# A change to a kernel

A Trainium2 kernel in raw Bass. Each change is traced through the code before it is run; then its result is given, and at the end why.

## The inputs

The reference program's inputs, by name, type and shape:

~~~text
L0_attn_hidden_states: float32 [4, 1024, 256]
L0_attn_w_q: float32 [64, 256]
L0_attn_w_k: float32 [64, 256]
L0_attn_w_v: float32 [64, 256]
L0_attn_w_o: float32 [256, 64]
L0_attn_gate: float32 [1]
L0_attn_memory: float32 [64, 64]
L0_attn_memory_norm: float32 [64]
L0_ffn_gate_w: float32 [2, 256]
L0_ffn_w1: float32 [2, 256, 1024]
L0_ffn_b1: float32 [2, 1024]
L0_ffn_w2: float32 [2, 1024, 256]
L0_ffn_b2: float32 [2, 256]
L0_ffn_sw1: float32 [256, 1024]
L0_ffn_sb1: float32 [1024]
L0_ffn_sw2: float32 [1024, 256]
L0_ffn_sb2: float32 [256]
L0_c: float32 [4, 256]
L0_wmod: float32 [256, 1536]
L1_attn_W_qkv: float32 [256, 768]
L1_attn_b_qkv: float32 [768]
L1_attn_W_out: float32 [256, 256]
L1_attn_b_out: float32 [256]
L1_ffn_router_w: float32 [256, 16]
L1_ffn_router_b: float32 [16]
L1_ffn_w_gate: float32 [16, 256, 352]
L1_ffn_w_up: float32 [16, 256, 352]
L1_ffn_w_down: float32 [16, 352, 256]
L1_ffn_sw_gate: float32 [256, 352]
L1_ffn_sw_up: float32 [256, 352]
L1_ffn_sw_down: float32 [352, 256]
L1_c: float32 [4, 256]
L1_wmod: float32 [256, 1536]
~~~

## The kernel

This version passes the check below. Parts that the changes do not touch are left out, as marked.

~~~python
from contextlib import ExitStack
import concourse.bass as bass
from concourse import mybir
F32 = mybir.dt.float32
F32R = mybir.dt.float32r
BF16 = mybir.dt.bfloat16
U32 = mybir.dt.uint32
ALU = mybir.AluOpType
ACT = mybir.ActivationFunctionType
AX = mybir.AxisListType
P = 128
B, S, D = 4, 1024, 256
# ... lines 13 to 15 left out
NT = B * NC
DM = 64
# ... lines 18 to 23 left out
HC = 5
E1, F1 = 16, 352
CAP = 640
SLOTS = E1 * CAP
ROW = D + 2
# ... lines 29 to 31 left out
class Steps:
    def __init__(self, names):
        self.names = names if isinstance(names, list) else names.split()
    def __call__(self, c, name):
        return c * len(self.names) + self.names.index(name) + 1
def reach(eng, sem, count):
    if not isinstance(count, int) or count > 0:
        eng.wait_ge(sem, count)
def apart(eng, sem, count, seen):
    if isinstance(count, int):
# ... lines 42 to 45 left out
def build(nc, a, out, stop=9):
    ctx = ExitStack()
    with ctx:
        def sb(name, shape, dt=F32, c=None):
# ... lines 50 to 52 left out
        X = ctx.enter_context(nc.psum_tensor("X", [P, 4, 512], F32))
        Y = ctx.enter_context(nc.psum_tensor("Y", [P, 4, 512], F32))
        dram = {
            "rows": nc.dram_tensor("expert_rows", [SLOTS, ROW], F32).ap(),
            "moe": nc.dram_tensor("moe_sum", [B * S, D], F32).ap(),
            "xres": nc.dram_tensor("x_residual", [B * S, D], F32).ap(),
# ... lines 59 to 65 left out
        k["scb"] = sb("scb", [P, 2, B, T2])
        k["mhalf"] = sb("mhalf", [P, B])
# ... lines 68 to 77 left out
        k["gbrow"] = sb("gbrow", [P, B, D])
# ... lines 79 to 120 left out
def setup(nc, sb, sem, a, k, w, X, Y, dram):
    with ExitStack() as s:
# ... lines 123 to 125 left out
        wm = t("wm", [P, T2, 6 * D])
# ... lines 127 to 130 left out
        sign = t("sign", [P, B * D])
        garow = t("garow", [DM, B, D])
        x_in, small_in, wm_in = (sem(n, s) for n in ("x_in", "small_in", "wm_in"))
        pool_did, act_did, vec_did, pe_did = (sem(n, s) for n in ("setup_pool", "setup_act", "setup_vec", "setup_pe"))
        V = Steps(["ones", "gwdiff", "gwd", "b2a", "b2b", "scale1", "gbge", "gbsign", "gbabs", "gb", "gbb",
                   "nsum", "flag", "den", "g", "gflag", "omg", "coef",
                   "gage", "gasign", "gaabs", "ga", "wog"])
        A = Steps(["silu", "b1", "b2", "gw", "eg", "qkT", "vT", "woT", "mod"])
        G = Steps("mhalf ident0 ident causal0 causal")
        T = Steps("wT mod garow")
        block = s.enter_context(nc.Block())
        @block.sync
        def _(sp):
            sp.dma_start(wm[:], a["L0_wmod"].rearrange("(t p) n -> p t n", p=P)).then_inc(wm_in, 16)
# ... lines 145 to 147 left out
        def _(pool):
            pool.memset(k["mhalf"][:], -0.5).then_inc(pool_did, 1)
# ... lines 150 to 158 left out
        def _(act):
# ... lines 160 to 179 left out
            nc.scalar.activation(k["scb"][:], X[:, 3, 30:46].rearrange("p (l b t) -> p l b t", l=2, b=B), ACT.Silu).then_inc(act_did, 1)
            nc.scalar.copy(w["b1"][:], X[:, 3, 0:24].rearrange("p (e h) -> p e h", e=3)).then_inc(act_did, 1)
            nc.scalar.copy(b2[:], X[:, 3, 24:30].rearrange("p (e t) -> p e t", e=3)).then_inc(act_did, 1)
            nc.scalar.copy(gw[:], X[:, 3, 46:50].rearrange("p (e t) -> p e t", e=2)).then_inc(act_did, 1)
            nc.scalar.activation(gv[:, 0:1], gcol[:], ACT.Exp, scale=-1.0).then_inc(act_did, 1)
            nc.scalar.copy(w["wqkT"][:], X[:, 0, 0:2 * P].rearrange("p (t n) -> p t n", t=T2)).then_inc(act_did, 1)
            nc.scalar.copy(w["wvT"][:], X[:, 1, 0:2 * DM].rearrange("p (t n) -> p t n", t=T2)).then_inc(act_did, 1)
            nc.scalar.copy(woT[:], X[0:DM, 2, 0:D]).then_inc(act_did, 1)
            act.wait_ge(pe_did, T(0, "mod"))
            nc.scalar.copy(k["mod"][:], X[:, 3, 64:112].rearrange("p (j t b) -> p j t b", j=6, t=T2)).then_inc(act_did, 1)
        @block.tensor
        def _(pe):
# ... lines 192 to 201 left out
            mod_columns(pe, X[:, 3, 64:112], wm, k["scb"][:, 0], range(12)).then_inc(pe_did, 1)
            mod_rows(pe, Y, wm, k["scb"][:, 0], 2, DM).then_inc(pe_did, 1)
        @block.vector
        def _(v):
# ... lines 206 to 212 left out
            v.tensor_tensor(b2s[:], b2[:, 1], b2[:, 2], ALU.add).then_inc(vec_did, 1)
            v.wait_ge(vec_did, V(0, "b2a"))
            v.tensor_tensor(b2s[:], b2s[:], b2[:, 0], ALU.add).then_inc(vec_did, 1)
            v.wait_ge(act_did, A(0, "mod"))
            mod = k["mod"]
            v.tensor_scalar(mod[:, 1:5:3], mod[:, 1:5:3], 1.0, None, ALU.add).then_inc(vec_did, 1)
            gate(v, vec_did, V, ("gbge", "gbsign", "gbabs", "gb"), mod[:, 5].rearrange("p t b -> p (t b)"),
                 mod[:, 2].rearrange("p t b -> p (t b)"), sign[:, 0:8])
            v.wait_ge(vec_did, V(0, "gb"))
# ... lines 222 to 227 left out
            v.tensor_scalar(gv[:, 2:3], gv[:, 0:1], 1.0, None, ALU.add).then_inc(vec_did, 1)
# ... lines 229 to 232 left out
            v.tensor_scalar(gv[:, 3:4], gv[:, 2:3], -1.0, 1.0, ALU.mult, ALU.add).then_inc(vec_did, 1)
# ... lines 234 to 236 left out
            v.wait_ge(pe_did, T(0, "garow"))
            gate(v, vec_did, V, ("gage", "gasign", "gaabs", "ga"), Y[0:DM, 0:2].rearrange("p a n -> p (a n)"),
                 garow[:].rearrange("p b d -> p (b d)"), sign[0:DM, :])
            v.wait_ge(vec_did, V(0, "ga"))
            v.wait_ge(act_did, A(0, "woT"))
            v.tensor_tensor(w["wog"][:], garow[:], woT[:].unsqueeze(1).to_broadcast([DM, B, D]), ALU.mult).then_inc(vec_did, 1)
# ... lines 243 to 246 left out
def mod_columns(pe, o, wm, scb, tiles):
    for i, jt in enumerate(tiles):
        for t_ in range(T2):
            ins = pe.matmul(o[:, i * B:(i + 1) * B], wm[:, t_, jt * P:(jt + 1) * P], scb[:, :, t_],
                            start=t_ == 0, stop=t_ == T2 - 1)
    return ins
def mod_rows(pe, Y, wm, scb, j, m):
    for b in range(B):
        for t_ in range(T2):
            ins = pe.matmul(Y[0:m, b // 2, (b % 2) * D:(b % 2 + 1) * D], scb[:, b, t_:t_ + 1].to_broadcast([P, m]),
                            wm[:, t_, j * D:(j + 1) * D], start=t_ == 0, stop=t_ == T2 - 1)
    return ins
def gate(v, done, V, steps, src, dst, sign):
    v.tensor_scalar(sign, src, 0.0, None, ALU.is_ge).then_inc(done, 1)
    v.wait_ge(done, V(0, steps[0]))
    v.tensor_scalar(sign, sign, 2.0, -1.0, ALU.mult, ALU.add).then_inc(done, 1)
    v.wait_ge(done, V(0, steps[1]))
    v.tensor_tensor(dst, src, sign, ALU.mult).then_inc(done, 1)
    v.wait_ge(done, V(0, steps[2]))
    v.scalar_tensor_tensor(out=dst, in0=dst, scalar=0.25, in1=sign, op0=ALU.max, op1=ALU.mult).then_inc(done, 1)
LN_VEC = "stats aggr eps sq sqv half rstd xn".split()
LN_POOL = ["pow"]
# ... lines 269 to 276 left out
def norm_stats(v, ln, done, V, c, x):
    apart(v, done, V(c - 1, "xn"), ln.seen)
# ... lines 279 to 286 left out
    v.tensor_scalar(ln.ve[:], ln.mv[:, :, 1], LN_EPS, None, ALU.add).then_inc(done, 1)
def norm_vector(v, ln, done, V, c, x, xn, pool, pow_count, free, free_count):
# ... lines 289 to 293 left out
    v.tensor_scalar(ln.q[:], ln.q[:], -0.5, 1.5, ALU.mult, ALU.add).then_inc(done, 1)
# ... lines 295 to 298 left out
    for b in range(B):
        ins = v.tensor_scalar(xn[:, b, :], x[:, b, c, 0:D], ln.mv[:, b, 0:1], ln.y[:, b:b + 1], ALU.subtract, ALU.mult)
    ins.then_inc(done, 1)
def norm_pool(pool, ln, done, mhalf, vec, vec_count):
    pool.wait_ge(vec, vec_count)
    pool.tensor_tensor(ln.y[:], ln.ve[:], mhalf[:], ALU.pow).then_inc(done, 1)
# ... lines 305 to 319 left out
def layer0(nc, sb, sem, a, k, w, X, Y, dram):
    with ExitStack() as s:
        t = lambda n, shape, dt=F32: sb(n, shape, dt, s)
        x, mod, ident = k["x"], k["mod"], k["ident"]
        lna, lnf = Norm(sb, sem, s, "lna"), Norm(sb, sem, s, "lnf")
        xn = t("xn", [P, B, D])
# ... lines 326 to 349 left out
        IV, IA, IT = Steps(LN_VEC + "mask0 mask1 hi lo".split()), Steps("h"), Steps("xT gate")
# ... lines 351 to 374 left out
        def pipeline(eng, start, turn, end):
            start()
            turn(0, True, False)
            with eng.Fori(1, NC - 1) as c:
# ... lines 379 to 382 left out
        def _(sp):
            sp.dma_start(y[:], a["L1_wmod"].rearrange("(t p) n -> p t n", p=P)[:, :, 0:2 * D]).then_inc(mod1_in, 16)
            for i, (src, _, _) in enumerate(parts):
# ... lines 386 to 393 left out
            sp.dma_start(dram["rows"].rearrange("(p q) (i r) -> p (q i) r", p=P, i=2),
# ... lines 395 to 397 left out
        def _(pool):
# ... lines 399 to 408 left out
            def start():
# ... lines 410 to 412 left out
                norm_pool(pool, lna, ap, k["mhalf"], av, AV(0, "eps"))
                for i in range(NW):
                    if i == 10:
                        norm_pool(pool, lnf, ip, k["mhalf"], iv, IV(0, "eps"))
                    split(i)
            def turn(c, ahead, behind):
                mask(c)
                if ahead:
                    norm_pool(pool, lna, ap, k["mhalf"], av, AV(c + 1, "eps"))
                mask_rest(c)
                if ahead:
                    norm_pool(pool, lnf, ip, k["mhalf"], iv, IV(c + 1, "eps"))
            pipeline(pool, start, turn, lambda: None)
        @block.scalar
        def _(act):
# ... lines 428 to 430 left out
            def attn_sigma(c):
# ... lines 432 to 439 left out
                act.copy(vaug[:, :, 0:DM], X[:, 0, 0:B * DM].rearrange("p (b d) -> p b d", b=B)).then_inc(aa, 1)
            def attn_comb(c):
                act.wait_ge(at, AT(c, "combT"))
                act.copy(cT[:], X[0:DM, 2]).then_inc(aa, 1)
# ... lines 444 to 446 left out
            def hidden(c, i):
# ... lines 448 to 453 left out
                act.copy(hidh[:, i % 3], hid[:, i % 2]).then_inc(fa, 1)
# ... lines 455 to 461 left out
            def start():
                def split(i0, i1):
                    for i in range(i0, i1):
                        act.wait_ge(whole[i % 3], 16 * (i // 3 + 1))
                        act.copy(parts[i][1], raws[i]).then_inc(high, 1)
                act.wait_ge(mod1_t, 1)
                m4 = Y[:, 3, 0:4 * B].rearrange("p (j t b) -> p j t b", j=2, t=T2)
                act.copy(k["mod1"][:, 0], m4[:, 0]).then_inc(mod1_a, 1)
                act.add(k["mod1"][:, 1], m4[:, 1], 1.0).then_inc(mod1_a, 1)
# ... lines 471 to 494 left out
        def _(v):
# ... lines 496 to 500 left out
            def attn_stats(c):
                norm_stats(v, lna, av, AV, c, x)
            def attn_norm(c):
                norm_vector(v, lna, av, AV, c, x, xn, ap, AP(c, "pow"), it, IT(c - 1, "xT"))
            def attn_sigma(c):
                v.wait_ge(aa, AA(c, "exp"))
                v.tensor_tensor(sg[:], ex[:], sg[:], ALU.add).then_inc(av, 1)
# ... lines 508 to 513 left out
            def attn_weights(c):
                v.wait_ge(at, AT(c, "state"))
                v.wait_ge(init, 3)
                v.tensor_tensor(state[:], state[:], X[0:DM, 1, 0:B * (DM + 1)].rearrange("p (b d) -> p b d", b=B), ALU.add).then_inc(av, 1)
# ... lines 518 to 523 left out
            def attn_combine(c):
# ... lines 525 to 528 left out
                v.tensor_tensor(comb[:], comb[:], memn[:], ALU.add).then_inc(av, 1)
            def attn_add(c):
                v.wait_ge(at, AT(c, "out"))
                v.tensor_tensor(x[:, :, c, 0:D], x[:, :, c, 0:D], X2.rearrange("p (b d) -> p b d", b=B), ALU.add).then_inc(av, 1)
# ... lines 533 to 535 left out
            def input_norm(c):
                norm_vector(v, lnf, iv, IV, c, x, xn, ip, IP(c, "pow"), at, AT(c, "xT"))
            def input_masks(c):
                v.wait_ge(it, IT(c, "gate"))
# ... lines 540 to 542 left out
            def inputs(c):
                v.wait_ge(ia, IA(c, "h"))
                if isinstance(c, int) and c == 0:
# ... lines 546 to 553 left out
            def result(c):
                v.wait_ge(rt, RES(c, "done"))
                v.tensor_tensor(x[:, :, c, 0:D], x[:, :, c, 0:D], X2.rearrange("p (b d) -> p b d", b=B), ALU.add).then_inc(rv, 1)
# ... lines 557 to 590 left out
        def _(pe):
# ... lines 592 to 594 left out
            def attn_in(c):
                pe.wait_ge(av, AV(c, "xn"))
                reach(pe, rv, RES(c - 2, "done"))
                transpose_chunk(pe, X, xn, ident).then_inc(at, 1)
# ... lines 599 to 640 left out
            def inputs_in(c):
                pe.wait_ge(iv, IV(c, "xn"))
                pe.wait_ge(av, AV(c, "x"))
                transpose_chunk(pe, X, xn, ident).then_inc(it, 1)
            def gate(c):
                pe.wait_ge(ia, IA(c, "h"))
                for t_ in range(T2):
                    ins = pe.matmul(X[:, 2], w["gwd"][:, t_, :], hF[:, t_, :], start=t_ == 0, stop=t_ == T2 - 1)
                ins.then_inc(it, 1)
# ... lines 650 to 666 left out
            def down(c, i):
                e, h = divmod(i, HT0)
                pe.wait_ge(low, step(c, i))
                if i == 0:
                    reach(pe, ra, RES(c - 1, "done"))
                    if isinstance(c, int) and c == 0:
# ... lines 673 to 684 left out
            def start():
                pe.wait_ge(mod1_in, 16)
                mod_columns(pe, Y[:, 3, 0:4 * B], y, k["scb"][:, 1], range(4)).then_inc(mod1_t, 1)
                for part in (attn_in, attn_qkv, attn_scores, attn_values, attn_turn, attn_out, inputs_in, gate):
                    part(0)
            def turn(c, ahead, behind):
                for i in range(NSTEP):
# ... lines 692 to 714 left out
                    if ahead and i == 21:
                        gate(c + 1)
# ... lines 717 to 721 left out
def layer1_weights(nc, sb, s):
# ... lines 723 to 727 left out
    w["bog"] = sb("bog1", [P, B, D], F32, s)
    w["cb"], w["sb"] = sb("cbrow", [P, B, D], F32, s), sb("sbrow", [P, B, D], F32, s)
# ... lines 730 to 733 left out
def layer1_attention(nc, sb, sem, a, k, w, X, Y, dram, shared):
    with ExitStack() as s:
        t = lambda n, shape, dt=F32: sb(n, shape, dt, s)
        x, mod, ident, hm, par = k["x"], k["mod1"], k["ident"], w["hm"], w["par"]
        lna, lnf = Norm(sb, sem, s, "ln1a"), Norm(sb, sem, s, "ln1f")
        R = 4 * B
        xn, xnf = t("xn1", [P, B, D]), t("xnf", [P, B, D])
        hT = t("b_hT", [P, T2, B, HC * P])
# ... lines 742 to 757 left out
        ov, oa, ot = (sem(n, s) for n in ("output_vec", "output_act", "output_pe"))
        nv, np_, na, nt = (sem(n, s) for n in ("norm_vec", "norm_pool", "norm_act", "norm_pe"))
        fv, fp, fa, ft = (sem(n, s) for n in ("route_vec", "route_pool", "route_act", "route_pe"))
        stored = sem("stream_stored", s)
        wm = t("wm1", [P, T2, 4 * D])
        qkv, wout, bout = t("qkv_raw", [P, T2, 3 * D]), t("wout_raw", [P, T2, D]), t("bout_raw", [P, D])
        sign, garow = t("sign1", [P, B * D]), t("garow1", [P, B, D])
        loads, loads2 = sem("loads1", s), sem("loads1_more", s)
        wa, wv, wt = (sem(n, s) for n in ("weights1_act", "weights1_vec", "weights1_pe"))
        WV = Steps("lo hm par0 par1 gage gasign gaabs ga wog bog gbge gbsign gbabs gb")
        WA, WT_ = Steps("hi sb cb"), Steps("ga gb sb cb")
        seen_v, seen_p = (sem(f"win_seen_{e}", s) for e in ("vec", "pool"))
        NV, NP, NA, NT_ = Steps(LN_VEC), Steps(LN_POOL), Steps("h"), Steps("xT")
        SV, SP = Steps("win0 win1 qk"), Steps("bias")
        SA, ST = Steps("win0 win1 pairs vT"), Steps("qk scores vT")
        PV, PA = Steps("even scores max sub sum recip prob pair0 pair1 pairsT attT"), Steps("exp diag")
        OV, OA, OT = Steps("zT z x"), Steps("zpairs"), Steps("z out")
        FV = Steps(LN_VEC + "scale h logits top topi kept".split())
        FP = Steps(LN_POOL + ["gate", "x"])
        FA, FT_ = Steps("hT keep"), Steps("hT logits")
# ... lines 778 to 783 stand in the diff
            turn(2, True, True, True, True)
            with eng.Fori(3, NC - 1) as c:
                turn(c, True, True, True, True)
            turn(NC - 1, True, True, True, False)
            turn(NC, False, True, True, False)
            turn(NC + 1, False, False, True, False)
        @block.sync
        def _(sp):
            first = (
                (qkv[:], a["L1_attn_W_qkv"].rearrange("(t p) n -> p t n", p=P)),
                (wm[:], a["L1_wmod"].rearrange("(t p) n -> p t n", p=P)[:, :, 2 * D:6 * D]),
            )
            then = (
                (w["bqk"][:], a["L1_attn_b_qkv"][0:2 * D].partition_broadcast(P)),
                (w["bv"][:, 0:1], a["L1_attn_b_qkv"][2 * D:2 * D + P].rearrange("(p o) -> p o", o=1)),
# ... lines 799 to 804 left out
            for dst, src in first:
                sp.dma_start(dst, src).then_inc(loads, 16)
            for dst, src in then:
                sp.dma_start(dst, src).then_inc(loads2, 16)
            sp.dma_start(shared["raw"][:, 0], a["L1_ffn_sw_gate"].rearrange("(t p) n -> p t n", p=P)).then_inc(shared["loads"], 16)
            sp.dma_start(shared["raw"][:, 1], a["L1_ffn_sw_up"].rearrange("(t p) n -> p t n", p=P)).then_inc(shared["loads"], 16)
            sp.dma_start(shared["rawd"][:, 0:2], a["L1_ffn_sw_down"][0:2 * P].rearrange("(t p) n -> p t n", p=P)).then_inc(shared["loads"], 16)
            sp.dma_start(shared["rawd"][0:F1 - 2 * P, 2], a["L1_ffn_sw_down"][2 * P:F1]).then_inc(shared["loads"], 16)
            def store(c):
                sp.wait_ge(fp, FP(c, "x"))
                sp.dma_start(dram["xres"].rearrange("(b c p) d -> p b c d", b=B, p=P)[:, :, c, :], xp[:]).then_inc(stored, 16)
            store(0)
            with sp.Fori(1, NC) as c:
                store(c)
# ... lines 819 to 829 stand in the diff
                norm_pool(pool, lnf, fp, k["mhalf"], fv, FV(c, "eps"))
                pool.wait_ge(fv, FV(c, "h"))
                reach(pool, stored, 16 * c)
                pool.tensor_tensor(xp[:], h[:], k["gbrow"][:], ALU.mult).then_inc(fp, 1)
# ... lines 834 to 839 stand in the diff
                    route(c - 2)
            pipeline(pool, turn)
        @block.scalar
        def _(act):
            def norm(c):
                act.wait_ge(nt, NT_(c, "xT"))
                for b in range(B):
                    for t_ in range(T2):
                        ins = act.activation(hT[:, t_, b, bass.ds(c * P, P)], Y[:, t_, b * P:(b + 1) * P], ACT.Identity,
                                             bias=mod[:, 0, t_, b:b + 1], scale=mod[:, 1, t_, b:b + 1])
                ins.then_inc(na, 1)
# ... lines 851 to 859 stand in the diff
                    act.copy(win[:, 0, :, :, i * WIN:(i + 1) * WIN].rearrange("p t b n -> p (t b) n"),
                             hT[:].rearrange("p t b n -> p (t b) n")[:, :, bass.ds(c * WIN + first, WIN)]).then_inc(sa, 1)
            def pairs(c):
                act.wait_ge(st, ST(c, "scores"))
                reach(act, pv, PV(c - 1, "scores"))
                for q in range(4):
                    part = slice(32 * q, 32 * q + 32)
                    ins = act.copy(raw[part], X[part].rearrange("p b (r n) -> p (b r) n", n=P)[:, :, part])
                ins.then_inc(sa, 1)
            def values(c):
                act.wait_ge(st, ST(c, "vT"))
                reach(act, ot, OT(c - 1, "z"))
                for g in range(T2):
                    ins = act.activation(vT[:, g].rearrange("p b i n -> p (b i n)"), X[:, g], ACT.Identity, bias=w["bv"][:, g:g + 1])
                ins.then_inc(sa, 1)
# ... lines 875 to 879 left out
                reach(act, ot, OT(c - 1, "z"))
                for h in range(8):
                    ins = act.mul(abd[:, :, h, :], attT[:], hm[:, h:h + 1])
                ins.then_inc(pa, 1)
            def split(c):
                act.wait_ge(ot, OT(c, "z"))
                reach(act, ov, OV(c - 1, "zT"))
                for i in range(2):
                    ins = act.mul(zp[:, :, i, :], Y[:, 2:4].rearrange("p a (r d) -> p (a r) d", d=HD), par[:, i:i + 1])
                ins.then_inc(oa, 1)
            def keep(c):
                act.wait_ge(fp, FP(c, "x"))
                act.copy(x[:, :, c, 0:D], h[:]).then_inc(fa, 1)
            def routed(c):
# ... lines 894 to 919 stand in the diff
            def norm(c):
                norm_stats(v, lna, nv, NV, c, x)
                norm_vector(v, lna, nv, NV, c, x, xn, np_, NP(c, "pow"), nt, NT_(c - 1, "xT"))
# ... lines 923 to 931 stand in the diff
                    cols = slice(i * WIN, (i + 1) * WIN)
                    hi, lo = (win[:, j, :, :, cols].rearrange("p t b n -> p (t b) n") for j in range(2))
                    v.tensor_tensor(lo, hT[:].rearrange("p t b n -> p (t b) n")[:, :, bass.ds(c * WIN + first, WIN)],
                                    hi.bitcast(F32), ALU.subtract).then_inc(sv, 1)
            def projections(c):
                v.wait_ge(st, ST(c, "qk"))
                v.tensor_tensor(qk[:], X[:], w["bqk"][:].unsqueeze(1).to_broadcast([P, B, 2 * D]), ALU.add).then_inc(sv, 1)
            def less_max(c):
                v.wait_ge(sa, SA(c, "pairs"))
                v.tensor_scalar(sc[:], raw[:, :, 0:HD], par[:, 0:1], None, ALU.mult).then_inc(pv, 1)
                v.wait_ge(pv, PV(c, "even"))
                v.scalar_tensor_tensor(out=sc[:], in0=raw[:, :, HD:2 * HD], scalar=par[:, 1:2], in1=sc[:], op0=ALU.mult, op1=ALU.add).then_inc(pv, 1)
                v.wait_ge(pv, PV(c, "scores"))
                v.reduce_max(mx[:], sc[:], AX.X).then_inc(pv, 1)
                v.wait_ge(pv, PV(c, "max"))
                v.tensor_tensor(sc[:], sc[:], mx[:].unsqueeze(2).to_broadcast([P, R, HD]), ALU.subtract).then_inc(pv, 1)
            def softmax(c):
# ... lines 949 to 961 left out
                v.tensor_tensor(attT[:], prT[:, :, 0, :], prT[:, :, 1, :], ALU.add).then_inc(pv, 1)
            def turned(c):
                v.wait_ge(oa, OA(c, "zpairs"))
                v.transpose(zT[:].rearrange("p r i d -> p (r i d)"), zp[:].rearrange("p r i d -> p (r i d)")).then_inc(ov, 1)
                v.wait_ge(ov, OV(c, "zT"))
                reach(v, ot, OT(c - 1, "out"))
                four = lambda i: zT[:, :, i, :].rearrange("p (r q) d -> p r q d", q=WIN // HD)
                v.tensor_tensor(z[:].rearrange("p b g (w d q) -> p (b g w) q d", w=2, d=HD), four(0), four(1), ALU.add).then_inc(ov, 1)
            def add(c):
                v.wait_ge(ot, OT(c, "out"))
                apart(v, sp_, SP(c, "bias"), seen_v)
                v.tensor_tensor(x[:, :, c, 0:D], x[:, :, c, 0:D], bd(Y2), ALU.add).then_inc(ov, 1)
            def stats(c):
                apart(v, ov, OV(c, "x"), lnf.seen)
# ... lines 976 to 981 stand in the diff
                v.wait_ge(fv, FV(c, "scale"))
                v.tensor_tensor(h[:], h[:], w["sb"][:], ALU.add).then_inc(fv, 1)
            def logits(c):
                v.wait_ge(ft, FT_(c, "logits"))
                reach(v, fv, FV(c - 1, "kept"))
                v.tensor_tensor(lg[:], Y[:, 2, 0:B * E1].rearrange("p (b e) -> p b e", b=B),
                                w["rb"][:].unsqueeze(1).to_broadcast([P, B, E1]), ALU.add).then_inc(fv, 1)
            def largest(c):
                apart(v, fv, FV(c, "logits"), seen_v)
                for b in range(B):
                    ins = v.max(top[:, b, :], lg[:, b, :])
                ins.then_inc(fv, 1)
                apart(v, fv, FV(c, "top"), seen_v)
                for b in range(B):
                    ins = v.max_index(topi[:, b, :], top[:, b, :], lg[:, b, :])
                ins.then_inc(fv, 1)
                v.tensor_copy(k["logits"][:, :, c, :], lg[:])
                v.tensor_copy(k["top"][:, :, c, :], top[:, :, 0:2])
                v.wait_ge(fv, FV(c, "topi"))
                v.tensor_copy(k["topi"][:, :, c, :], topi[:, :, 0:2]).then_inc(fv, 1)
            window(0)
            v.reduce_sum(hm[:], ident[:].rearrange("p (h d) -> p h d", d=HD), AX.X).then_inc(wv, 1)
            pairs = hm[:].rearrange("p (q r) -> p r q", r=2)
            v.wait_ge(wv, WV(0, "hm"))
            for i in range(2):
# ... lines 1007 to 1040 stand in the diff
            bs = [slice(b * P, (b + 1) * P) for b in range(B)]
            def norm(c):
                pe.wait_ge(nv, NV(c, "xn"))
# ... lines 1044 to 1061 stand in the diff
                        ins = product3(pe, X[:, b], win[:, 0, t_, b, :], win[:, 1, t_, b, :],
                                       w["qkvh"][:, t_, 0:2 * D], w["qkvl"][:, t_, 0:2 * D], t_ == 0, t_ == T2 - 1)
                ins.then_inc(st, 1)
            def scores(c):
                pe.wait_ge(sv, SV(c, "qk"))
                for b in range(B):
                    for wi in range(2):
                        part = slice(WIN * (1 - wi), WIN * (2 - wi))
                        for g in range(T2):
                            r = 2 * (b % 2) + g
                            ins = pe.matmul(X[:, 2 * wi + b // 2, r * P:(r + 1) * P], qk[part, b, g * P:(g + 1) * P],
                                            qk[part, b, D + g * P:D + (g + 1) * P], start=True, stop=True)
                ins.then_inc(st, 1)
            def values(c):
                pe.wait_ge(sa, SA(c, "pairs"))
                for g in range(T2):
                    for t_ in range(T2):
                        cols = slice(2 * D + g * P, 2 * D + (g + 1) * P)
                        ins = product3(pe, X[:, g], w["qkvh"][:, t_, cols], w["qkvl"][:, t_, cols],
                                       win[:, 0, t_], win[:, 1, t_], t_ == 0, t_ == T2 - 1)
                ins.then_inc(st, 1)
            def weigh(c):
                pe.wait_ge(pa, PA(c, "diag"))
                if isinstance(c, int) and c == 0:
                    pe.wait_ge(wa, WA(0, "cb"))
                reach(pe, fv, FV(c - 2, "logits"))
                pe.wait_ge(sa, SA(c, "vT"))
                Y23 = Y[:, 2:4].rearrange("p a n -> p (a n)")
                for b in range(B):
                    for g in range(T2):
                        for wi in range(2):
                            n = ((b * T2 + g) * 2 + wi) * WIN
                            r = 2 * (B * wi + b) + g
                            ins = pe.matmul(Y23[:, n:n + WIN], abd[:, r].rearrange("p h d -> p (h d)"), vT[:, g, b, 1 - wi, :],
                                            start=True, stop=True)
# ... lines 1097 to 1102 stand in the diff
                        ins = pe.matmul(Y2[:, b * D:(b + 1) * D], z[:, b, g, :], w["wog"][:, b, g, :], start=g == 0, stop=g == T2 - 1)
                ins.then_inc(ot, 1)
            def turn_in(c, after):
                if after:
                    pe.wait_ge(oa, OA(c + 1, "zpairs"))
                pe.wait_ge(fv, FV(c, "h"))
                transpose_chunk(pe, Y[:, 2:4], h, ident).then_inc(ft, 1)
            def logits(c):
                pe.wait_ge(fa, FA(c, "hT"))
                for b in range(B):
                    for t_ in range(T2):
                        ins = pe.matmul(Y[:, 2, b * E1:(b + 1) * E1], hfT[:, t_, bs[b]], w["rw"][:, t_, :], start=t_ == 0, stop=t_ == T2 - 1)
                ins.then_inc(ft, 1)
# ... lines 1116 to 1131 stand in the diff
class Unit:
    def __init__(self, pair, q):
        self.pair, self.q = pair, q
        self.u = 2 * pair + q
    def next(self):
        return Unit(self.pair + self.q, 1 - self.q)
    def last(self):
        return Unit(self.pair - 1 + self.q, 1 - self.q)
class Swiglu:
    PRE_A, PRE_V, PRE_T = ["hin0", "hin1"], ["hin0", "hin1"], ["turn0", "turn1"]
    MAIN_A = [f"{n}{f}" for f in range(3) for n in ("silu", "hi")]
    MAIN_V = [f"{n}{f}" for f in range(3) for n in ("mul", "lo")]
    MAIN_T = [f"{n}{f}" for f in range(3) for n in ("gate", "up")]
    def __init__(self, nc, sb, sem, s, name, X, Y, ident, tiles, halves, units):
        self.X, self.Y, self.ident, self.tiles, self.halves, self.units = X, Y, ident, tiles, halves, units
# ... lines 1147 to 1158 left out
    def run(self, turn, first, end):
        first(Unit(0, 0))
        turn(Unit(0, 0), True, False)
        turn(Unit(0, 1), True, True)
        with self.eng.Fori(1, self.units // 2 - 1) as i:
# ... lines 1164 to 1168 left out
    def turn_in(self, pe, un, t, rows):
# ... lines 1170 to 1174 left out
        for j in range(self.tiles):
            ins = pe.transpose(Y2[:, j * P:(j + 1) * P], rows[:, j, t * P:(t + 1) * P], self.ident[:])
        ins.then_inc(self.pre_t, 1)
    def gate_up(self, pe, un, f, wg, wu):
# ... lines 1179 to 1181 left out
        for base, wt, name in ((0, wg, "gate"), (2, wu, "up")):
            if name == "gate":
# ... lines 1184 to 1191 left out
            for hf, (n0, n) in enumerate(self.halves):
                for t in range(T2):
                    ins = product3(pe, self.X[0:m, base + hf, 0:n], wt[0][:, t, f0:f0 + m], wt[1][:, t, f0:f0 + m],
                                   self.hin[:, un.q, 0, t, n0:n0 + n], self.hin[:, un.q, 1, t, n0:n0 + n], t == 0, t == T2 - 1)
            ins.then_inc(self.main_t, 1)
    def down(self, pe, un, wd):
        pe.wait_ge(self.main_v, self.MV(un.u, "lo2"))
        for j in range(self.tiles):
# ... lines 1200 to 1203 left out
            for f, (_, m) in enumerate(FT):
                rows = slice(j * P, (j + 1) * P)
                ins = product3(pe, self.Y[:, 2 + j % 2, 0:D], self.acth[0:m, un.q, f, rows], self.actl[0:m, un.q, f, rows],
                               wd[0][0:m, f, :], wd[1][0:m, f, :], f == 0, f == 2)
            ins.then_inc(self.down_t, 1)
    def hin_hi(self, act, un, t):
# ... lines 1210 to 1212 left out
        act.copy(self.hin[:, un.q, 0, t, :], self.Y[:, 0:2].rearrange("p a n -> p (a n)")[:, 0:n]).then_inc(self.pre_a, 1)
# ... lines 1214 to 1218 left out
    def silu(self, act, un, f):
        m = FT[f][1]
        act.wait_ge(self.main_t, self.MT(un.u, f"gate{f}"))
# ... lines 1222 to 1225 left out
        act.copy(self.acth[0:m, un.q, f, :], self.act[0:m, f, :]).then_inc(self.main_a, 1)
    def take_down(self, act, un, scale=None, free=None):
        for j in range(self.tiles):
# ... lines 1229 to 1231 left out
            if scale is None:
                ins = act.copy(self.out[:, un.q, j, :], self.Y[:, 2 + j % 2, 0:D])
# ... lines 1234 to 1249 left out
def expert_inputs(sb, sem, s):
    return {
        "raw": sb("ew_raw", [P, 2, 2, T2, F1], F32, s), "rawd": sb("ew_rawd", [P, 2, 3, D], F32, s),
        "rows": sb("ew_rows", [P, 2, CAP // P, ROW], F32, s),
        "weights_in": [sem(f"ew_weights{q}", s) for q in range(2)], "rows_in": [sem(f"ew_rows{q}", s) for q in range(2)],
    }
def load_expert_weights(sp, a, pre, un):
    q = un.q
    e_of = lambda name: a[name][un.u] if isinstance(un.u, int) else a[name][bass.ds(un.u, 1)].rearrange("o k n -> (o k) n")
# ... lines 1259 to 1266 left out
def load_expert_rows(sp, dram, pre, un):
    sp.dma_start(pre["rows"][:, un.q], dram["rows"][bass.ds(un.u * CAP, CAP)].rearrange("(j p) r -> p j r", p=P)).then_inc(pre["rows_in"][un.q], 16)
def shared_and_routing(nc, sb, sem, a, k, X, Y, dram, shared, pre):
    with ExitStack() as s:
# ... lines 1271 to 1277 left out
        rows = t("sw_rows", [P, 2, 4, D])
# ... lines 1279 to 1287 left out
        keep, tot, incl = t("keep", [P, E1, NT]), t("tot", [P, E1, NT]), t("incl", [P, E1, NT])
        before = t("before", [P, NT, E1])
# ... lines 1290 to 1305 left out
        def _(sp):
            def load(un):
                reach(sp, sw.pre_t, sw.PT(un.u - 2, "turn1"))
                sp.dma_start(rows[:, un.q], tiles[:, bass.ds(4 * un.u, 4), 0:D]).then_inc(rows_in[un.q], 16)
            def first(un):
# ... lines 1311 to 1314 left out
            def turn(un, after, before_):
                if after and before_:
                    load(un.next())
                if before_:
# ... lines 1319 to 1323 left out
            sw.run(turn, first, store)
# ... lines 1325 to 1331 left out
        def _(pool):
# ... lines 1333 to 1339 left out
            for kk in range(NK):
# ... lines 1341 to 1344 left out
                for tt in range(NT):
                    pool.indirect_dma_start(dram["rows"], bass.IndirectOffsetOnAxis(slot[:, kk, tt:tt + 1], 0), tiles[:, tt, :], None,
# ... lines 1347 to 1350 left out
        def _(act):
            act.wait_ge(loads, 16 * 4)
            for i, (dst, src) in enumerate(((wg[0][:], raw[:, 0]), (wu[0][:], raw[:, 1]), (wd[0][:, 0:2], rawd[:, 0:2]),
                                            (wd[0][0:F1 - 2 * P, 2], rawd[0:F1 - 2 * P, 2]))):
                act.copy(dst, src).then_inc(wts_a, 1)
            def first(un):
# ... lines 1357 to 1362 left out
                act.copy(tri[:], trif[:]).then_inc(rt_a, 1)
                act.activation(onesb[:], trif[:], ACT.Identity, bias=1.0, scale=0.0).then_inc(rt_a, 1)
            def turn(un, after, before_):
# ... lines 1366 to 1368 left out
                if before_:
# ... lines 1370 to 1377 left out
            sw.run(turn, first, down)
        def did(ins):
            ins.then_inc(rt_v, 1)
        def route_pairs(v):
# ... lines 1382 to 1392 left out
            did(v.tensor_tensor(cnt[:].rearrange("p (t e) -> p t e", e=E1), one_hot[:, 0], one_hot[:, 1], ALU.add))
            did(v.memset(keep[:], 1.0))
            v.wait_ge(rt_v, RV(0, "keep1"))
            did(v.memset(keep[:, :, 0:1], 0.0))
        def route_tiles_before(v):
# ... lines 1398 to 1400 left out
            flat = lambda ap: ap.rearrange("p e t -> p (e t)")
            did(v.tensor_tensor_scan(flat(incl[:]), flat(keep[:]), flat(tot[:]), 0.0, ALU.mult, ALU.add))
# ... lines 1403 to 1405 left out
            did(v.tensor_tensor(before[:], Y[:, 2, 0:NT * E1].rearrange("p (t e) -> p t e", e=E1), incl[:].rearrange("p e t -> p t e"), ALU.add))
# ... lines 1407 to 1415 left out
        def route_weights(v):
# ... lines 1417 to 1423 left out
            did(v.scalar_tensor_tensor(out=val[:, 0], in0=z[:], scalar=1e-9, in1=e2[:], op0=ALU.add, op1=ALU.add))
# ... lines 1425 to 1432 left out
            did(v.scalar_tensor_tensor(out=slotf[:], in0=ti[:], scalar=float(CAP), in1=pos[:], op0=ALU.mult, op1=ALU.add))
            v.wait_ge(rt_v, RV(0, "slotf"))
            did(v.tensor_scalar(pos[:], inside[:], -float(4 * SLOTS), float(4 * SLOTS), ALU.mult, ALU.add))
            v.wait_ge(rt_v, RV(0, "over"))
            did(v.tensor_tensor(slot[:], slotf[:], pos[:], ALU.add))
# ... lines 1438 to 1442 left out
        def _(v):
            for i, (lo, src, hi) in enumerate(((wg[1][:], raw[:, 0], wg[0][:]), (wu[1][:], raw[:, 1], wu[0][:]),
# ... lines 1445 to 1448 left out
            def first(un):
# ... lines 1450 to 1452 left out
            def turn(un, after, before_):
                routing = isinstance(un.u, int) and un.u == 0
# ... lines 1455 to 1468 left out
            sw.run(turn, first, lambda un: None)
        @block.tensor
        def _(pe):
# ... lines 1472 to 1477 left out
            def turn_in(un, t_):
                pe.wait_ge(rows_in[un.q], 16 * (un.pair + 1))
                sw.turn_in(pe, un, t_, rows[:, un.q])
            def first(un):
                for t_ in range(T2):
                    turn_in(un, t_)
            def turn(un, after, before_):
# ... lines 1485 to 1487 left out
                if before_:
                    if isinstance(un.u, int) and un.u == 1:
# ... lines 1490 to 1498 left out
            sw.run(turn, first, lambda un: sw.down(pe, un, wd))
def experts(nc, sb, sem, a, k, X, Y, dram, pre):
    with ExitStack() as s:
        t = lambda n, shape, dt=F32: sb(n, shape, dt, s)
        NTE = CAP // P
        sw = Swiglu(nc, sb, sem, s, "expert", X, Y, k["ident"], NTE, [(0, CAP // 2), (CAP // 2, CAP // 2)], E1)
        raw, rawd, rows, weights_in, rows_in = (pre[n] for n in ("raw", "rawd", "rows", "weights_in", "rows_in"))
        wgu = [t(f"ew_{n}", [P, 2, 2, T2, F1], F32R) for n in ("h", "l")]
        wdn = [t(f"ew_d{n}", [P, 2, 3, D], F32R) for n in ("h", "l")]
        wt = t("ew_weight", [P, 2, NTE])
# ... lines 1509 to 1517 left out
        def _(sp):
            def load(un):
                if isinstance(un.u, int) and un.u < 2:
# ... lines 1521 to 1535 left out
        def _(pool):
            def add(un):
                reach(pool, added[1 - un.q], 16 * NTE * (un.pair + un.q))
                pool.wait_ge(meta, ME(un.u, "idx"))
                for j in range(NTE):
                    apart(pool, sw.down_a, sw.DN(un.u, f"tile{j}"), seen)
                    pool.indirect_dma_start(dram["moe"], bass.IndirectOffsetOnAxis(idx[:, un.q, j:j + 1], 0), sw.out[:, un.q, j, :], None,
                                            compute_op=ALU.add,
                                            bounds_check=B * S - 1, oob_is_err=False).then_inc(added[un.q], 16)
# ... lines 1545 to 1557 left out
            def first(un):
                split_in(un)
                split_out(un)
            def turn(un, after, before):
                if before:
                    add(un.last())
# ... lines 1564 to 1567 left out
            sw.run(turn, first, add)
# ... lines 1569 to 1571 left out
        def _(act):
            def split(un):
                act.wait_ge(weights_in[un.q], 64 * (un.pair + 1))
                reach(act, sw.main_t, sw.MT(un.u - 2, "up2"))
                act.copy(wgu[0][:, un.q], raw[:, un.q]).then_inc(high, 1)
            def first(un):
# ... lines 1578 to 1592 left out
            def down(un):
                sw.take_down(act, un, wt[:, un.q], (added[un.q], 16 * NTE * un.pair))
            sw.eng = act
            sw.run(turn, first, down)
        @block.vector
        def _(v):
            def tokens(un):
# ... lines 1600 to 1602 left out
                v.tensor_copy(wt[:, q], rows[:, q, :, D]).then_inc(meta, 1)
                v.tensor_scalar(none[:, q], rows[:, q, :, D + 1], 0.0, float(4 * SLOTS), ALU.is_equal, ALU.mult).then_inc(meta, 1)
                v.wait_ge(meta, ME(un.u, "none"))
                reach(v, added[q], 16 * NTE * un.pair)
                v.scalar_tensor_tensor(out=idx[:, q], in0=rows[:, q, :, D + 1], scalar=-1.0, in1=none[:, q], op0=ALU.add, op1=ALU.add).then_inc(meta, 1)
            def first(un):
# ... lines 1609 to 1622 left out
            sw.run(turn, first, lambda un: None)
        @block.tensor
        def _(pe):
# ... lines 1626 to 1628 left out
            def turn_in(un, t_):
                pe.wait_ge(rows_in[un.q], 16 * (un.pair + 1))
                sw.turn_in(pe, un, t_, rows[:, un.q])
            def first(un):
# ... lines 1633 to 1649 left out
            sw.run(turn, first, down)
def final(nc, sb, sem, k, dram, out):
    with ExitStack() as s:
# ... lines 1653 to 1677 left out
        def _(v):
            for i in range(n):
# ... lines 1680 to 1683 left out
                v.tensor_tensor(o[:, i % 2], m[:, i % 2], k["gbrow"][:, b:b + 1, :].to_broadcast([P, G, D]), ALU.mult).then_inc(vec, 1)
                v.wait_ge(vec, 2 * i + 1)
                v.tensor_tensor(o[:, i % 2], o[:, i % 2], x[:, b, c:c + G, 0:D], ALU.add).then_inc(vec, 1)
# ... lines 1687 to 1705 left out
~~~

## The check

Each version is built for the chip and then run in the instruction-level simulator with its race detector on. The run must end, and the outputs must be finite and agree with the reference within bounds. A version can fail by a data race, a semaphore race, a deadlock, NaN or inf, wrong values, a read of memory that it has not written, or a refusal by the build. The simulator fills memory that was never written with NaN and refuses most reads of bytes that still belong to an earlier tile. The race detector takes semaphore waits and drains, with what follows from them, as order. Queue order serves between TensorE's matmuls and transposes, except in the row-tile case below; on another engine it does not order a compute instruction's write after an earlier compute instruction's read, whatever the distance. It also counts as data races, when nothing orders them, two engines on one PSUM bank and 32-partition quadrant, reads included; two matmuls from different row tiles of one tiling mode into one bank and quadrant; and two Pool instructions in which different Q7 cores both read or both write the same 16 partitions, the cores being counted from each operand's start partition. A wait on an engine's compute instruction covers its earlier compute instructions. Most reads of SBUF or PSUM bytes last written under another tensor's name are refused, padding included.

## Change 1, to the kernel above

~~~diff
--- before.py
+++ after.py
@@ -778,6 +778,8 @@
         block = s.enter_context(nc.Block())
         Y2 = Y[:, 0:2].rearrange("p a n -> p (a n)")
         bd = lambda ap: ap.rearrange("p (b d) -> p b d", b=B)
+        def norm_due(c):
+            return isinstance(c, int) and c + 2 < HC
         def pipeline(eng, turn):
             turn(0, True, False, False, True)
             turn(1, True, True, False, True)
@@ -819,11 +821,10 @@
             sp.wait_ge(stored, 16 * NC)
         @block.gpsimd
         def _(pool):
-            norm_pool(pool, lna, np_, k["mhalf"], nv, NV(0, "eps"))
-            with pool.Fori(1, HC) as c:
+            def norm(c):
                 norm_pool(pool, lna, np_, k["mhalf"], nv, NV(c, "eps"))
-            pool.wait_ge(wv, WV(0, "bog"))
-            pool.wait_ge(nv, NV(HC - 1, "xn"))
+            norm(0)
+            norm(1)
             def bias(c):
                 pool.tensor_tensor(x[:, :, c, 0:D], x[:, :, c, 0:D], w["bog"][:], ALU.add).then_inc(sp_, 1)
             def route(c):
@@ -834,6 +835,11 @@
                 apart(pool, fp, FP(c, "gate"), seen_p)
                 pool.tensor_tensor(xp[:], xp[:], x[:, :, c, 0:D], ALU.add).then_inc(fp, 1)
             def turn(c, a, b, d, more):
+                if norm_due(c):
+                    norm(c + 2)
+                    if c == 0:
+                        pool.wait_ge(wv, WV(0, "bog"))
+                    pool.wait_ge(nv, NV(c + 2, "xn"))
                 if a:
                     bias(c)
                 if d:
@@ -851,9 +857,8 @@
             norm(0)
             act.wait_ge(loads, 32)
             act.copy(w["qkvh"][:], qkv[:]).then_inc(wa, 1)
-            for c in range(1, HC):
-                norm(c)
-            act.wait_ge(na, NA(HC - 1, "h"))
+            norm(1)
+            act.wait_ge(na, NA(1, "h"))
             def window(c):
                 reach(act, st, ST(c - 1, "vT"))
                 for i, first in ((0, STEP), (1, 0)):
@@ -894,26 +899,33 @@
                 act.wait_ge(ft, FT_(c, "hT"))
                 act.copy(hfT[:].rearrange("p t n -> p (t n)"), Y[:, 2:4].rearrange("p a n -> p (a n)")).then_inc(fa, 1)
             window(0)
-            act.wait_ge(wt, WT_(0, "sb"))
-            act.copy(w["sb"][:].rearrange("p b d -> p (b d)"), Y[:, 2:4].rearrange("p a n -> p (a n)")).then_inc(wa, 1)
-            act.wait_ge(wt, WT_(0, "cb"))
-            act.add(w["cb"][:].rearrange("p b d -> p (b d)"), Y[:, 0:2].rearrange("p a n -> p (a n)"), 1.0).then_inc(wa, 1)
             act.wait_ge(loads2, 16 * 7)
             def turn(c, a, b, d, more):
+                if norm_due(c):
+                    norm(c + 2)
                 if b:
                     split(c - 1)
                 if a:
                     pairs(c)
                 if d:
                     routed(c - 2)
-                    keep(c - 2)
+                if isinstance(c, int) and c == 0:
+                    act.wait_ge(wt, WT_(0, "sb"))
+                    act.copy(w["sb"][:].rearrange("p b d -> p (b d)"), Y[:, 2:4].rearrange("p a n -> p (a n)")).then_inc(wa, 1)
                 if a:
                     exp(c)
+                if norm_due(c):
+                    act.wait_ge(na, NA(c + 2, "h"))
                 if more:
                     window(c + 1)
                 if a:
                     values(c)
                     diagonal(c)
+                if d:
+                    keep(c - 2)
+                if isinstance(c, int) and c == 0:
+                    act.wait_ge(wt, WT_(0, "cb"))
+                    act.add(w["cb"][:].rearrange("p b d -> p (b d)"), Y[:, 2:4].rearrange("p a n -> p (a n)"), 1.0).then_inc(wa, 1)
             pipeline(act, turn)
         @block.vector
         def _(v):
@@ -923,9 +935,8 @@
             norm(0)
             v.wait_ge(wa, WA(0, "hi"))
             v.tensor_tensor(w["qkvl"][:], qkv[:], w["qkvh"][:].bitcast(F32), ALU.subtract).then_inc(wv, 1)
-            with v.Fori(1, HC) as c:
-                norm(c)
-            v.wait_ge(na, NA(HC - 1, "h"))
+            norm(1)
+            v.wait_ge(na, NA(1, "h"))
             def window(c):
                 for i, first in ((0, STEP), (1, 0)):
                     v.wait_ge(sa, SA(c, f"win{i}"))
@@ -976,6 +987,7 @@
                 norm_stats(v, lnf, fv, FV, c, x)
             def normed(c):
                 norm_vector(v, lnf, fv, FV, c, x, xnf, fp, FP(c, "pow"), fv, FV(c - 1, "scale"))
+            def modulated(c):
                 v.wait_ge(fv, FV(c, "xn"))
                 reach(v, fa, FA(c - 1, "keep"))
                 v.tensor_tensor(h[:], xnf[:], w["cb"][:], ALU.mult).then_inc(fv, 1)
@@ -1007,34 +1019,42 @@
                 v.reduce_sum(par[:, i:i + 1], pairs[:, i], AX.X).then_inc(wv, 1)
             v.wait_ge(wt, WT_(0, "ga"))
             flat = lambda ap: ap.rearrange("p b d -> p (b d)")
-            gate(v, wv, WV, ("gage", "gasign", "gaabs", "ga"), X[:, 0:2].rearrange("p a n -> p (a n)"), flat(garow[:]), sign[:])
+            gate(v, wv, WV, ("gage", "gasign", "gaabs", "ga"), Y[:, 2:4].rearrange("p a n -> p (a n)"), flat(garow[:]), sign[:])
             v.wait_ge(wv, WV(0, "ga"))
             v.wait_ge(loads2, 16 * 7)
             for g in range(T2):
                 ins = v.tensor_tensor(w["wog"][:, :, g, :], garow[:], wout[:, g:g + 1, :].to_broadcast([P, B, D]), ALU.mult)
             ins.then_inc(wv, 1)
             v.tensor_tensor(w["bog"][:], garow[:], bout[:].unsqueeze(1).to_broadcast([P, B, D]), ALU.mult).then_inc(wv, 1)
-            v.wait_ge(wt, WT_(0, "gb"))
-            gate(v, wv, WV, ("gbge", "gbsign", "gbabs", "gb"), X[:, 2:4].rearrange("p a n -> p (a n)"), flat(k["gbrow"][:]), sign[:])
-            v.wait_ge(wa, WA(0, "cb"))
             def turn(c, a, b, d, more):
                 if d:
                     stats(c - 2)
                     normed(c - 2)
                 if a:
                     projections(c)
+                if norm_due(c):
+                    norm(c + 2)
+                if d:
+                    modulated(c - 2)
                 if b:
                     turned(c - 1)
+                if isinstance(c, int) and c == 0:
+                    v.wait_ge(wt, WT_(0, "gb"))
+                    gate(v, wv, WV, ("gbge", "gbsign", "gbabs", "gb"), Y[:, 2:4].rearrange("p a n -> p (a n)"), flat(k["gbrow"][:]), sign[:])
                 if a:
                     less_max(c)
                     softmax(c)
+                if norm_due(c):
+                    v.wait_ge(na, NA(c + 2, "h"))
+                if more:
+                    window(c + 1)
                 if b:
                     add(c - 1)
-                if more:
-                    window(c + 1)
                 if d:
                     logits(c - 2)
                     largest(c - 2)
+                if isinstance(c, int) and c == 0:
+                    v.wait_ge(wa, WA(0, "cb"))
             pipeline(v, turn)
         @block.tensor
         def _(pe):
@@ -1044,18 +1064,17 @@
                 reach(pe, na, NA(c - 1, "h"))
                 transpose_chunk(pe, Y, xn, ident).then_inc(nt, 1)
             scb = k["scb"][:, 1]
+            def rows(name, j):
+                before_ = {"ga": None, "gb": (wv, WV(0, "gaabs")), "sb": (wv, WV(0, "gbabs")), "cb": (wa, WA(0, "sb"))}[name]
+                if before_:
+                    pe.wait_ge(*before_)
+                mod_rows(pe, Y[:, 2:4], wm, scb, j, P).then_inc(wt, 1)
             norm(0)
             pe.wait_ge(loads, 32)
-            for c, (o, j) in enumerate(((X[:, 0:2], 0), (X[:, 2:4], 3), (Y[:, 2:4], 1))):
-                mod_rows(pe, o, wm, scb, j, P).then_inc(wt, 1)
-                norm(c + 1)
-            norm(4)
-            pe.wait_ge(na, NA(HC - 1, "h"))
-            mod_rows(pe, Y[:, 0:2], wm, scb, 2, P).then_inc(wt, 1)
+            rows("ga", 0)
+            norm(1)
             def projections(c):
                 pe.wait_ge(sv, SV(c, "win1"))
-                if isinstance(c, int) and c == 0:
-                    pe.wait_ge(wv, WV(0, "gb"))
                 reach(pe, sa, SA(c - 1, "vT"))
                 for b in range(B):
                     for t_ in range(T2):
@@ -1097,6 +1116,8 @@
                 ins.then_inc(ot, 1)
             def out(c):
                 pe.wait_ge(ov, OV(c, "z"))
+                if norm_due(c + 1):
+                    pe.wait_ge(na, NA(c + 3, "h"))
                 reach(pe, ov, OV(c - 1, "x"))
                 for b in range(B):
                     for g in range(T2):
@@ -1116,16 +1137,27 @@
             def turn(c, a, b, d, more):
                 if a:
                     projections(c)
+                if norm_due(c):
+                    if c == 2:
+                        pe.wait_ge(ov, OV(0, "x"))
+                    norm(c + 2)
+                first = isinstance(c, int) and c == 0
+                if first:
+                    rows("gb", 3)
                 if b:
                     weigh(c - 1)
                 if a:
                     scores(c)
+                if first:
+                    rows("sb", 1)
                 if d:
                     turn_in(c - 2, b)
+                if a:
+                    values(c)
+                if first:
+                    rows("cb", 2)
                 if b:
                     out(c - 1)
-                if a:
-                    values(c)
                 if d:
                     logits(c - 2)
             pipeline(pe, turn)
~~~

### Trace

1. The diff, hunk by hunk.
 - Setup: a new `norm_due(c)`, true for an int c with c + 2 < HC.
 - Pool: the Fori over norms becomes `norm(0)`, `norm(1)`, and `norm(c + 2)` at the head of `turn`. The waits on "bog" and "xn" move there. Touches `lna`, np_, nv, wv.
 - Activation: norms 2 to 4 move into turns 0 to 2. The `w["sb"]` and `w["cb"]` copies move into turn 0, `cb` now from Y[:, 2:4]. `keep` comes later in the turn.
 - Vector: norms 2 to 4 move after `projections(c)`. `normed` is split into `normed` and `modulated`. Both gates read Y[:, 2:4]. `window(c + 1)` comes before `add`.
 - Tensor: all four `mod_rows` go to Y[:, 2:4] (Y banks 2 and 3), norms to Y[:, 0:2]. `values` comes before `out`, and `out` waits for a norm. The wait on "gb" before `projections(0)` is gone.

2. Which turns carry a norm? With HC = 5, `norm_due` holds for c = 0, 1, 2, so norms 2, 3, 4 run in turns 0, 1, 2. Here the index of `Fori(3, NC - 1)` is no int, and for the int turns from NC - 1 on c + 2 < HC fails, so later turns carry none. `pipeline` calls `turn(0, True, False, False, True)`, `turn(1, True, True, False, True)` and `turn(2, True, True, True, True)` with ints. Turn 2 is therefore the only one with both a norm and `d` true.

3. Step order of wv, wa and wt. Vector gives lo, hm, par0, par1, the four ga steps, wog, bog, then the gb steps in turn 0: the order of WV. Activation gives hi, sb, cb, as WA. Tensor gives ga, gb, sb, cb, as WT_. The counts agree.

4. Are the reused Y banks 2 and 3 guarded in turn 0? `rows("gb", 3)` waits for WV "gaabs", and the gate reads `src` only in its first and third instructions, so both reads are done. `rows("sb", 1)` waits for "gbabs" likewise. `rows("cb", 2)` waits for WA "sb", the Activation read of those banks. `weigh(0)` waits for WA "cb" before it writes them. Closed. The wait on "gb" before `projections(0)` protected X, which the gates no longer read, so its removal leaves no hazard.

5. Are Y banks 0 and 1 guarded? Tensor's `norm(c)` has `reach(pe, na, NA(c - 1, "h"))`, so Activation has read the previous transpose. `out(0)` in turn 1 waits for NA(3, "h") because `norm_due(1)` holds, and `out(1)` in turn 2 for NA(4, "h"). In turn 2 Tensor waits for OV(0, "x") before `norm(4)`, so Vector's `add(0)` has read `Y2`. Closed on the banks.

6. Can turn 0 finish?
 - Vector: `projections(0)`, then `norm(2)`, whose "eps" releases Pool's `norm(2)`; Pool's "pow" lets Vector finish "xn". Pool's "bog" wait was met before Vector entered its turns.
 - Tensor: transposes chunk 2, issues gb, then scores, which need only Vector's "qk".
 - Activation: `norm(2)`, then `pairs(0)`, then waits for sb. Tensor issues sb after "gbabs", which Vector reaches before `less_max(0)`. `exp(0)` follows.
 - Tensor's `values(0)` needs "pairs", already given, and releases Activation's `window(1)`; cb follows "sb". Vector's last wait is for WA "cb".

 No cycle.

7. Can turn 1 finish? Vector: `projections(1)`, `norm(3)`, `turned(0)`. Pool: `norm(3)` first, `bias(1)`; `d` is false, so no `route`. Activation's `split(0)` needs Tensor's `weigh(0)`, which comes after Tensor's `norm(3)` and before scores. Tensor's `values(1)` needs "pairs" of 1, which Activation issues after `split(0)`. `out(0)` needs `turned(0)` and NA(3, "h"). Vector's `add(0)` needs `out(0)` and SP(0, "bias"), given in Pool's turn 0. No cycle.

8. Does Pool's bias write an x chunk before its norm has read it? `bias(0)` comes after NV(2, "xn"), which is past norm 0; `bias(1)` after NV(3, "xn"); `bias(2)` after NV(4, "xn"). Each wait covers the lower chunk. Closed.

9. Turn 2, Pool. `norm_due(2)` is true, so the first instruction is in `norm(4)`: `norm_pool(pool, lna, np_, k["mhalf"], nv, NV(c, "eps"))` with c = 4. Its opening line is `pool.wait_ge(vec, vec_count)`. NV has the eight names of LN_VEC, "eps" at index 2, so the wait is nv >= 4·8 + 3 = 35. Only afterwards come `bias(2)` and, under `if d:`, `route(0)`. `route` contains `norm_pool(pool, lnf, fp, k["mhalf"], fv, FV(c, "eps"))`, the instruction that raises fp to FP(0, "pow") = 1.

10. Turn 2, Vector. The body starts `if d: stats(c - 2); normed(c - 2)`, that is `stats(0)` and `normed(0)`. `normed(0)` calls `norm_vector(v, lnf, fv, FV, c, x, xnf, fp, FP(c, "pow"), ...)`. Its remaining work needs `ln.y`, which `norm_pool` writes with `ALU.pow`; for `lnf` in this block the first such write is in Pool's `route(0)`. The lines of `norm_vector` that wait are left out, but it is handed the semaphore `fp` and the count FP(0, "pow") = 1 for that purpose. Vector issues `projections(2)` and `norm(4)`, whose `norm_stats` gives NV(4, "eps"), only after `normed(0)`.

11. Is there another source for either count? nv after Vector's norms 0 to 3 stands at 4·8 = 32, below 35, and only Vector's `norm(4)` raises it. fp stands at 0, and Pool raises it only in `route`: "pow" in `norm_pool`, then "gate" and "x". Splitting `modulated` off does not help, since the pow wait belongs to `normed`, still ahead of `norm(4)`. Pool waits for Vector's nv = 35 and Vector for Pool's fp = 1: a closed cycle on every schedule, as each queue meets its waits in program order. Turns 0 and 1 escaped only because `d` was false.

12. What happens to the rest? Tensor goes past `projections(2)` and stops in `norm(4)` at NV(4, "xn"). Activation stops in `norm(4)` at NT_(4, "xT"). Sync's `store(0)` waits for FP(0, "x"). Every engine is then idle on a wait.

13. Could a race come first? Among the new accesses in turns 0 and 1, the reused Y banks (steps 4 and 5) and the x chunks (step 8) are closed by waits. The moved `window(c + 1)` still has Activation's `reach(act, st, ST(c - 1, "vT"))` and Vector's wait for win0/win1, so `win` is not overwritten early. The move of `keep` takes effect after the cycle. The fault met first is the cycle in turn 2: Pool's `norm(4)` stands ahead of `route(0)`, while Vector's `normed(0)` stands ahead of `norm(4)`. The forecast is a deadlock.

Verdict before the run: it deadlocks (chance of passing: 3 in 100).

### Result

The version deadlocked.

~~~text
DeadlockException: Deadlock detected!
simulate(): machine quiescent with 30 timeline(s) still parked — deadlock:
  core 0 I-3075: parked on SemWait { wait: SyncWait { sync_type: semaphore, id: 154, ant_name: Some("route_pool"), wait_mode: sem_ge_imm, wait_value: Some(3), wait_reg: None }, receive_overhead_ns: 0 }
  core 0 I-3110: parked on SemWait { wait: SyncWait { sync_type: semaphore, id: 149, ant_name: Some("norm_vec"), wait_mode: sem_ge_imm, wait_value: Some(35), wait_reg: None }, receive_overhead_ns: 35 }
  core 0 I-3284: parked on SemWait { wait: SyncWait { sync_type: semaphore, id: 152, ant_name: Some("norm_pe"), wait_mode: sem_ge_imm, wait_value: Some(5), wait_reg: None }, receive_overhead_ns: 8 }
[cut]
~~~

## Trying a fix

Step 11's cycle: norm_vec 35 at I-3110 is Pool's NV(4, "eps"); norm_pe 5 at I-3284 and route_pool 3 at I-3075 are step 12's Activation and Sync. Vector's line is cut. Vector must run norm(4) before normed(0): reordering Pool alone leaves route(0) awaiting modulated(0)'s "h".

~~~diff
--- before.py
+++ after.py
@@ -1028,4 +1028,6 @@
             v.tensor_tensor(w["bog"][:], garow[:], bout[:].unsqueeze(1).to_broadcast([P, B, D]), ALU.mult).then_inc(wv, 1)
             def turn(c, a, b, d, more):
+                if norm_due(c):
+                    norm(c + 2)
                 if d:
                     stats(c - 2)
@@ -1033,6 +1035,4 @@
                 if a:
                     projections(c)
-                if norm_due(c):
-                    norm(c + 2)
                 if d:
                     modulated(c - 2)
~~~

Vector's norm(4) now needs only Pool's pow and NT_(3, "xT"), given in turn 1, so it raises nv to 35 and then finishes "xn". Pool goes on to route(0), which meets normed(0). Turns 0 and 1 likewise need only earlier transposes, and no step count changes. The risk is a race in turn 2 or later that the deadlock hid, around `keep` or the Y banks; the printed waits appear to close those, so a pass is likely. Chance of passing: 87 in 100.

The patched version passed the check.

The run confirms that Vector's new order removes the deadlock and that no hidden fault fails the check; the patched version was not run on a chip. It cures the fault but gives up the placement of norms 2 to 4 behind `projections(c)`. The try's "Vector must run norm(4) before normed(0)" and "reordering Pool alone leaves route(0) awaiting" are too wide: on Pool, in turn 2, `norm(4)` followed by its "xn" wait, both moved inside `route(0)` between its `norm_pool` and its wait for "h", also breaks the cycle; that place is untested.

## Why change 1 failed

An engine does not reach a later increment while it waits, so two engines stop each other when each waits for an increment that the other issues only behind its own wait. The rule comes from the code. Before the change, Pool and Vector issued all the `lna` norms before `pipeline`, so none met `normed` inside a turn. A chip would hang too (not run), since the Trainium skill's page "Debugging Trainium Hangs" lists unsatisfiable semaphore waits as a cause.

The trace in hindsight. The forecast was right, and steps 9 to 11 decided it. Step 10 rested on left-out lines of `norm_vector`, and said so. The result bears out step 9's stop for Pool and step 12's for Activation, and fits its stop for Sync. The patched version keeps the moved Y banks of steps 4 and 5, so those closings stand under the check.

To carry over. When loop work is moved into pipeline turns on several engines, write each engine's order for every combination of flags that a turn takes, and check that no engines wait in a ring, each for an increment that the next issues only behind its own wait.
